# A change to a kernel

A Trainium2 kernel in raw Bass. Each change is traced through the code before it is run; then its result is given, and at the end why.

## The inputs

From the reference program:

~~~python
kernel_name = 'mk_sandwich_d1_jaxref_r8_07be8e'
~~~

The reference program's inputs, by name, type and shape:

~~~text
L0_attn_hidden_states: float32 [8, 512, 128]
L0_attn_Wq: float32 [256, 128]
L0_attn_Wk: float32 [256, 128]
L0_attn_Wv: float32 [1024, 128]
L0_attn_Wo: float32 [128, 1024]
L0_attn_g_weight: float32 [64]
L0_ffn_Wqkv: float32 [6, 128, 3072]
L0_ffn_q_scale: float32 [6, 64]
L0_ffn_k_scale: float32 [6, 64]
L0_ffn_Wo: float32 [6, 1024, 128]
L0_ffn_ln_g: float32 [6, 128]
L0_ffn_ln_b: float32 [6, 128]
L0_ffn_W1: float32 [6, 128, 682]
L0_ffn_b1: float32 [6, 682]
L0_ffn_W2: float32 [6, 341, 128]
L0_ffn_b2: float32 [6, 128]
~~~

## The kernel

This version passes the check below. Parts that the changes do not touch are left out, as marked.

~~~python
from contextlib import ExitStack
import numpy as np
import concourse.bass as bass
from concourse import mybir
F32 = mybir.dt.float32
F32R = mybir.dt.float32r
BF16 = mybir.dt.bfloat16
ACT = mybir.ActivationFunctionType
ALU = mybir.AluOpType
AX_X = mybir.AxisListType.X
NB, L, D = 8, 512, 128
DEPTH = 6
F1 = 341
FP = [(0, 114), (114, 114), (228, 113)]
EPS = 1e-5
NEG = -1.0e30
NS = 8 * NB * DEPTH
PARTS = [(0,), (1,), (2, 3)]
TWIN = np.arange(64) // 2 + 32 * (np.arange(64) % 2)
CONST = {}
CONST_COLS = 0
for _n, _w in (("ident", 128), ("cm", 128), ("om", 1), ("tri", 128), ("hsel", 64), ("hilo", 3), ("tsel", 256),
# ... lines 23 to 26 left out
KEPT = CONST["bsel"][0]
STAGED = {n: CONST[n][0] - KEPT for n in ("bsel", "mask")}
def constants():
    c = np.zeros((128, CONST_COLS), np.float32)
    def part(n):
        o, w = CONST[n]
        return c[:, o:o + w]
# ... lines 34 to 53 left out
    part("mask")[:] = np.tile(m, (1, 8))
# ... lines 55 to 65 left out
    def dims(a):
        return np.concatenate([a, a], 1)[:, TWIN]
# ... lines 68 to 72 left out
    def __init__(self):
        self.line, self.rank, self.count, self.bank, self.free = [], {}, {}, {}, {}
        self.ring, self.busy = [], {}
    def put(self, stage, *key, banks=()):
        n = self.count.get(stage, 0) + 1
        self.count[stage] = self.rank[stage, key] = n
        self.line.append((stage, key))
        for i, (at, by, of, last) in enumerate(banks):
            if at is None:
                at = self.ring.pop(0)
                self.ring.append(at)
            self.hold(at, stage, key, i)
            self.busy[at] = (by, of * (n - 1) + last)
        return n
    def hold(self, at, stage, key, i):
        self.bank[stage, key, i] = at
        self.free[stage, key, i] = self.busy.get(at)
    def keep(self, at, by, value):
        self.busy[at] = (by, value)
    def no(self, stage, *key):
        return self.rank[stage, key]
def turns(*gens):
    gens = list(gens)
    while gens:
        for g in list(gens):
            if not ahead(g):
                gens.remove(g)
def ahead(g, n=1):
    for _ in range(n):
        try:
            next(g)
        except StopIteration:
            return False
    return True
def norm_stages(o, kind, b):
    o.put("N1", kind, b, banks=[(None, "n1_act", 2, 2)])
    yield
    o.put("N2", kind, b, banks=[(None, "n2_dve", 1, 1)])
    yield
    o.put("N3", kind, b)
    yield
    rel = {"in": "in_dve", "mid": "mid_dve", "x": "xa_dve", "end": "end_dve"}[kind]
    per = 2 if kind == "x" else 1
    o.put("N4", kind, b, banks=[(None, rel, 1, 1)])
    o.keep(o.bank["N4", (kind, b), 0], rel, per * (b + 1))
def order():
    o = Order()
    o.ring = [6, 7]
    def norm(kind, b):
        rel, per = {"in": ("in_dve", 1), "mid": ("mid_dve", 1), "x": ("xa_dve", 2)}[kind]
        return [lambda: o.put("N1", kind, b, banks=[(None, "n1_act", 2, 2)]),
                lambda: (o.put("N2", kind, b, banks=[(None, "n2_dve", 1, 1)]), o.put("N3", kind, b)),
                lambda: (o.put("N4", kind, b, banks=[(None, rel, 1, 1)]), o.keep(o.bank["N4", (kind, b), 0], rel, per * (b + 1)))]
    def batch(b):
        at = {}
        def do(t, f, *a, **kw):
            at.setdefault(24 * b + t, []).append(lambda: f(*a, **kw))
# ... lines 130 to 134 left out
        for hp in range(8):
# ... lines 136 to 145 left out
        for hp in range(8):
# ... lines 147 to 170 left out
    def group(st, i, by, value):
        at = o.ring.pop(0)
        o.ring.append(at)
        o.hold(at, st, (i,), 0)
        o.busy[at] = (by, value)
        o.put(st, i)
# ... lines 177 to 193 left out
            o.put("TB", u, 1)
        elif k == 8:
            group("F5", u, "f5_dve", 2 * u + 2)
    def weights(l):
        o.put("LD", l)
    def prepare(l):
        group("WB", l, "wb_dve", l + 1)
    weights(0)
    prepare(0)
    vp = {7: (1, 0), 0: (0, 1), 1: (0, 2), 2: (0, 3), 3: (0, 4), 4: (0, 5), 5: (0, 6), 6: (0, 7)}
    for n in range(-8, NS + 9):
        u, k, m, p = n // 8, n % 8, n // 2, (n - 3) // 2
        even = n % 2 == 0
        scores, values = 0 <= m < NS // 2, 0 <= p < NS // 2
        ss = 0 <= n + 7 < NS
        if k == 0 and u % 8 == 2 and u // 8 + 1 < DEPTH:
            weights(u // 8 + 1)
        if k == 0 and u % 8 == 4 and u // 8 + 1 < DEPTH:
            prepare(u // 8 + 1)
        if even and scores:
            o.put("S1", m)
        if values:
# ... lines 216 to 251 left out
    def final(b):
        o.put("E1", b)
        yield
        yield from norm_stages(o, "end", b)
        o.put("E2", b)
        yield
        o.put("E3", b, banks=[(None, "e3_act", 1, 1)])
        yield
# ... lines 260 to 262 left out
def build(nc, xin, cst, awq, awk, awv, awo, wqkv, wo, w1, w2, vec, out):
    o = order()
    no = o.no
    with ExitStack() as ctx:
        def sb(name, shape, dt=F32, c=ctx):
            return c.enter_context(nc.sbuf_tensor(name, shape, dt))
        x1d = nc.dram_tensor("x1_scratch", (128, NB, L), F32, kind="Internal").ap()
        rootd = nc.dram_tensor("root_scratch", (2, 16, L), F32, kind="Internal").ap()
        PS = ctx.enter_context(nc.psum_tensor("PS", [128, 8, 512], F32))
        bank = [PS[:, i, :] for i in range(8)]
        X = sb("X", [128, NB, L + 1])
        C = sb("C", [128, KEPT])
        VEC = sb("VEC", [128, DEPTH, 16])
        identb = sb("identb", [128, 128], BF16)
        maskb = sb("maskb", [128, 512], BF16)
        N = [sb(f"N{i}", [128, 4, 4]) for i in range(3)]
        with ExitStack() as ca:
            WH = sb("WH", [128, 3072], F32R, ca)
            WL = sb("WL", [128, 3072], F32R, ca)
            WOA = sb("WOA", [128, 8, 128], F32, ca)
            V = sb("VA", [128, 4, 1024], F32, ca)
            AO = [sb(f"AO{i}", [128, 8, L], F32, ca) for i in range(2)]
            bselr = sb("bselr", [128, 1024], F32R, ca)
            cumt = [sb(f"cumt{i}", [128, 32], F32, ca) for i in range(2)]
            CS = [sb(f"CS{i}", [128, 4], F32, ca) for i in range(2)]
            XR = [sb(f"XR{i}", [128, L], F32, ca) for i in range(4)]
            T = [sb(f"T{i}", [128, L], F32, ca) for i in range(14)]
            SQ = [sb(f"sq{i}", [128, L], F32, ca) for i in range(5)]
            R = [sb(f"R{i}", [128, L], F32R, ca) for i in range(2)]
            XP = [(sb(f"XH{i}", [128, L], F32R, ca), sb(f"XL{i}", [128, L], F32R, ca)) for i in range(2)]
            P = [sb(f"PA{i}", [128, 2, L], F32, ca) for i in range(3)]
            QA = sb("QA", [128, 6, L], F32R, ca)
            KA = sb("KA", [128, 6, L], F32R, ca)
        W = [sb(f"W{i}", [128, 3072]) for i in range(2)]
        WO = [sb(f"WO{i}", [128, 8, 128]) for i in range(2)]
        W1 = [sb(f"W1{i}", [128, 688]) for i in range(2)]
        W2 = [sb(f"W2{i}", [128, 3, 128]) for i in range(2)]
        BI = [sb(f"BI{i}", [128, 8]) for i in range(2)]
        Q = sb("Q", [128, 8, L])
        K = sb("K", [128, 8, L])
        VV = sb("VV", [128, 4, 1024])
        AOT = sb("AOT", [128, 8, L])
        TPB = sb("TPB", [128, 5, 2, L])
        TR = [sb(f"TR{i}", [128, 2, L]) for i in range(2)]
        TP = [TPB[:, i, :, :] for i in range(4)]
        SX = [sb(f"SX{i}", [128, L]) for i in range(3)]
        SC = sb("SC", [128, 16, 2, 32])
        PP = [sb(f"PP{i}", [128, 2, 16, 32]) for i in range(2)]
        PX = [sb(f"PX{i}", [128, 16, 32]) for i in range(2)]
        MX = sb("MX", [128, 16])
        SM = sb("SM", [128, 16])
        RC = [sb(f"RC{i}", [128, 16]) for i in range(2)]
        NV = sb("NV", [128, 3, 128])
        RB = [sb(f"RB{i}", [128, 2, L]) for i in range(2)]
        XC = sb("XC", [128, L])
        H = [sb(f"H{i}", [128, L]) for i in range(3)]
        VAR = sb("VAR", [128, 4, 4])
        AOf = AO[0][:, :, :].rearrange("p a b -> p (a b)")
        Vf = V[:, :, :].rearrange("p a b -> p (a b)")
        yb, ssb, nb = bank[4], bank[5], bank[4]
        def cn(n, rows=128):
            at, w = CONST[n]
            return C[0:rows, at:at + w]
        ident, cmt = cn("ident"), cn("cm")
        class Sems(dict):
            def __missing__(self, n):
                self[n] = ctx.enter_context(nc.semaphore(n))
                return self[n]
        sem = Sems()
        class Waits:
            def __init__(self, e):
                self.e, self.seen = e, {}
            def wait_ge(self, name, value):
                if self.seen.get(name, 0) < value:
                    self.seen[name] = value
                    self.e.wait_ge(sem[name], value)
        def bk(stage, key, i=0):
            return bank[o.bank[stage, key, i]]
        def nbuf(kind, b):
            return N[{"in": 0, "mid": 1, "x": 2, "end": b % 2}[kind]]
        def nxc(kind, b):
            return TP[2 + b % 2][:, 0, :] if kind == "end" else T[{"in": 3, "mid": 4, "x": 5}[kind]][:, :]
        def nsq(kind, b):
            return SX[b % 2] if kind == "end" else SQ[0]
        def free(on, stage, key, i=0):
            f = o.free[stage, key, i]
            if f:
                on.wait_ge(f[0], f[1])
        def lb(u):
            return u // NB, u % NB
        def xready(u):
            l, b = lb(u)
            return ("f5_dve", 2 * (u - NB) + 2) if l else ("xa_dve", 16)
        def sync_program(e):
# ... lines 357 to 365 left out
            for st, key in o.line:
# ... lines 367 to 396 left out
                elif st == "NM2":
                    q, = key
                    if q > 1:
                        for n in (4 * q - 6, 4 * q - 5):
                            on.wait_ge(f"rb_in{n % 2}", 32 * (n // 2) + 32)
                    on.wait_ge("nm_dve", 4 * q + 4)
                    for c in range(4):
                        e.dma_start(rootd[q % 2, :, 128 * c:128 * c + 128], NV[32 * c:32 * c + 16, 2, :]).then_inc(sem[f"rr_in{q % 2}"], 16)
                elif st == "RB":
                    n, = key
                    q, at = n // 4, 4 * (n % 4)
                    if n > 1:
                        on.wait_ge("pr_pool", 2 * n - 2)
                    on.wait_ge(f"rr_in{q % 2}", 64 * (q // 2) + 64)
                    for s in range(2):
                        r = rootd[q % 2, at + 2 * s:at + 2 * s + 2, :].rearrange("(o w) c -> o w c", o=1)
                        e.dma_start(RB[n % 2][64 * s:64 * s + 64, :, :], r.broadcast_to([64, 2, L])).then_inc(sem[f"rb_in{n % 2}"], 16)
                elif st == "TT":
                    m, = key
                    a, z = PX[m % 2], PP[m % 2]
                    if m > 1:
                        on.wait_ge("pv_pe", 4 * m - 4)
                    on.wait_ge("tt_dve", 2 * m + 2)
                    e.dma_start(z[0:96, 1, :, :], a[32:128, :, :]).then_inc(sem[f"px_in{m % 2}"], 16)
                    e.dma_start(z[96:128, 1, :, :].rearrange("p (x c) a -> p x c a", c=4)[:, :, 0:3, :],
                                a[0:32, :, :].rearrange("p (x c) a -> p x c a", c=4)[:, :, 1:4, :]).then_inc(sem[f"px_in{m % 2}"], 16)
            for b in range(NB):
                on.wait_ge(f"y_out{b}", 16)
                on.wait_ge(f"x1_out{b}", 16)
        def tensor_program(e):
            on = Waits(e)
            def mm(dst, lhsT, rhs, start=True, stop=True, **kw):
                return e.matmul(dst, lhsT, rhs, start=start, stop=stop, **kw)
            def mm3(dst, lh, ll, rh, rl):
                mm(dst, lh, rh, True, False)
                mm(dst, lh, rl, False, False)
                return mm(dst, ll, rh, False, True)
            def spread(g, src):
                for k in range(4):
                    p = mm(g[:, 128 * k:128 * k + 128], src[:, k:k + 1].broadcast_to([128, 128]), ident)
                return p
            for st, key in o.line:
# ... lines 439 to 541 left out
                elif st == "AM":
# ... lines 543 to 545 left out
                    free(on, st, key)
                    mm(bk(st, key)[:, :], bselr[:, 128 * hp:128 * hp + 128], R[b % 2][:, :]).then_inc(sem["am_pe"], 1)
                elif st == "AO":
                    b, hp = key
# ... lines 550 to 561 left out
                    p.then_inc(sem["e3_pe"], 1)
                elif st == "WB":
                    l, = key
                    on.wait_ge("pad_pool", 1)
                    on.wait_ge("w1_in", 16 * l + 16)
                    free(on, st, key)
                    for i in range(6):
                        at = F1 * (i // 3) + FP[i % 3][0]
                        p = mm(bk(st, key)[0:114, i:i + 1], W1[l % 2][:, at:at + 114], VEC[:, l, 1:2])
                    p.then_inc(sem["wb_pe"], 1)
                elif st == "PJ":
                    i, = key
                    u, hp, w = i // 16, i // 2 % 8, i % 2
                    l, b = lb(u)
                    on.wait_ge("wqkv_in", 16 * l + 16)
                    on.wait_ge(*xready(u))
                    free(on, st, key)
                    c = slice(1024 * w + 128 * hp, 1024 * w + 128 * hp + 128)
                    mm(bk(st, key)[:, :], W[l % 2][:, c], X[:, b, 0:L]).then_inc(sem["pj_pe"], 1)
                elif st == "SS":
                    i, = key
                    if i % 8 == 0 and i:
# ... lines 584 to 590 left out
                elif st == "VP":
                    j, = key
                    u, hf, c = j // 8, j // 4 % 2, j % 4
                    l, b = lb(u)
                    on.wait_ge("wqkv_in", 16 * l + 16)
                    on.wait_ge(*xready(u))
                    free(on, st, key)
                    mm(bk(st, key)[:, :], X[:, b, 128 * c:128 * c + 128],
                       W[l % 2][:, 2048 + 512 * hf:2560 + 512 * hf]).then_inc(sem["vp_pe"], 1)
                elif st == "S1":
                    m, = key
                    if m:
                        on.wait_ge("s1_dve", 2 * m)
                    for s in range(2):
                        mm(bank[s][:, :], identb[:, :], maskb[:, :], True, False, skip_group_check=True)
                    on.wait_ge("pr_pool", 4 * m + 4)
                    for hp in range(2 * m % 8, 2 * m % 8 + 2):
                        for c in range(4):
# ... lines 609 to 641 left out
                elif st == "WO":
                    u, = key
                    l, b = lb(u)
                    on.wait_ge("wo_in", 16 * l + 16)
                    free(on, st, key)
                    on.wait_ge("pv_act", 4 * u + 4)
                    for hp in range(8):
                        p = mm(bk(st, key)[:, :], WO[l % 2][:, hp, :], AOT[:, hp, :], hp == 0, hp == 7)
                    p.then_inc(sem["wo_pe"], 1)
                elif st == "F1":
                    u, = key
                    l, b = lb(u)
                    on.wait_ge("wo_dve", 2 * u + 2)
                    free(on, st, key)
                    mm(bk(st, key)[:, :], cmt, X[:, b, 0:L]).then_inc(sem["f1_pe"], 1)
                elif st == "F2":
                    u, = key
                    on.wait_ge("f1_act", 2 * u + 1)
                    free(on, st, key)
                    for k in range(4):
# ... lines 662 to 668 left out
                elif st in ("F4g", "F4a"):
                    u, i = key[0] // 3, key[0] % 3
                    l, b = lb(u)
                    at, n = FP[i]
                    if st == "F4g":
                        at += F1
                    on.wait_ge("wb_pool", l + 1)
                    on.wait_ge("f3_dve", u + 1)
                    free(on, st, key)
                    mm(bk(st, key)[0:n, :], W1[l % 2][:, at:at + n], XC[:, :]).then_inc(sem["f4_pe"], 1)
                elif st == "F5":
                    u, = key
                    l, b = lb(u)
                    on.wait_ge(f"w2_in{l % 2}", 48 * (l // 2) + 48)
                    on.wait_ge("f4_dve", 3 * u + 3)
                    free(on, st, key)
                    for i, (at, n) in enumerate(FP):
                        p = mm(bk(st, key)[:, :], W2[l % 2][0:n, i, :], H[i][0:n, :], i == 0, i == 2)
                    p.then_inc(sem["f5_pe"], 1)
        def vector_program(e):
            on = Waits(e)
            def rsqrt(nt, at, n, name, r):
                v, x, u, w = (nt[:, i, at:at + n] for i in range(4))
                on.wait_ge(name + "_act", 2 * r)
                e.tensor_tensor(u, v, x, ALU.mult).then_inc(sem[name + "_dve"], 1)
                on.wait_ge(name + "_dve", 3 * r - 2)
                e.scalar_tensor_tensor(u, u, -0.5, x, ALU.mult, ALU.mult).then_inc(sem[name + "_dve"], 1)
                on.wait_ge(name + "_dve", 3 * r - 1)
                e.scalar_tensor_tensor(w, u, 1.5, x, ALU.add, ALU.mult).then_inc(sem[name + "_dve"], 1)
            def two_parts(w, h, key, st, name):
                r = no(st, *key)
                on.wait_ge(name + "_act", r)
                if r > 2:
                    on.wait_ge("am_pe", 8 * (r - 2))
                e.scalar_tensor_tensor(R[key[0] % 2][:, :], h[:, :], cn("hilo")[:, 2:3], w[:, :], ALU.mult,
                                       ALU.add).then_inc(sem[name + "_dve"], 1)
            def root(v, u, x, name, r):
                on.wait_ge(name.replace("2", "1") + "_act", 2 * r)
                e.tensor_tensor(u[:, :], v[:, :], x[:, :], ALU.mult).then_inc(sem[name + "_dve"], 1)
                on.wait_ge(name + "_dve", 3 * r - 2)
                e.scalar_tensor_tensor(u[:, :], u[:, :], -0.5, x[:, :], ALU.mult, ALU.mult).then_inc(sem[name + "_dve"], 1)
                on.wait_ge(name + "_dve", 3 * r - 1)
                e.scalar_tensor_tensor(x[:, :], u[:, :], 1.5, x[:, :], ALU.add, ALU.mult).then_inc(sem[name + "_dve"], 1)
# ... lines 712 to 722 left out
            for st, key in o.line:
# ... lines 724 to 795 left out
                elif st == "AZ":
                    b, = key
                    on.wait_ge("n1_act", 2 * no("N1", "mid", b))
                    on.wait_ge("n4_pe", no("N4", "mid", b))
                    e.tensor_tensor(T[6][:, :], T[4][:, :], bk("N4", ("mid", b))[:, :], ALU.mult).then_inc(sem["mid_dve"], 1)
                elif st == "AW":
                    b, = key
# ... lines 803 to 805 left out
                    on.wait_ge("n4_pe", no("N4", "x", b))
                    e.tensor_tensor(X[0:64, b, 0:L], T[5][0:64, :], g[0:64, :], ALU.mult).then_inc(sem["xa_dve"], 1)
                    e.tensor_tensor(X[64:128, b, 1:1 + L], T[5][64:128, :], g[64:128, :], ALU.mult).then_inc(sem["xa_dve"], 1)
                elif st == "E2":
                    b, = key
                    xc = TP[2 + b % 2][:, 0, :]
                    on.wait_ge("n1_act", 2 * no("N1", "end", b))
                    on.wait_ge("n4_pe", no("N4", "end", b))
                    e.tensor_tensor(xc, xc, bk("N4", ("end", b))[:, :], ALU.mult).then_inc(sem["end_dve"], 1)
                elif st == "WB":
                    l, = key
                    on.wait_ge("wb_pe", l + 1)
                    e.tensor_tensor(BI[l % 2][0:114, 0:6], bk(st, key)[0:114, 0:6], VEC[0:114, l, 2:8], ALU.add).then_inc(sem["wb_dve"], 1)
                elif st == "PJ":
                    i, = key
                    l, n, w = i // 128, i // 2, i % 2
# ... lines 822 to 824 left out
                    if n > 2:
                        on.wait_ge("ad_pool", 2 * n - 4)
                    on.wait_ge("pj_act", i + 1)
                    g = bk(st, key).rearrange("p (o c) -> p o c", o=1).broadcast_to([128, 2, 512])
                    e.scalar_tensor_tensor(TPB[:, n % 3:4 + n % 2:3 + n % 2 - n % 3, w, :], g, VEC[:, l, 9 + w:10 + w],
                                           C[:, at:at + 1024].rearrange("p (o c) -> p o c", o=2), ALU.mult,
                                           ALU.mult).then_inc(sem["pj_dve"], 1)
                elif st == "NM1":
                    q, = key
                    if q:
                        on.wait_ge("nm_dve", 4 * q)
                    on.wait_ge("ss_pe", 8 * q + 8)
                    e.tensor_scalar(NV[:, 0, :], nb[:, 0:128], 1e-24, None, ALU.max).then_inc(sem["nm_dve"], 1)
                elif st == "NM2":
                    q, = key
# ... lines 840 to 846 left out
                elif st == "S1":
# ... lines 848 to 851 left out
                    if m:
                        on.wait_ge("s1_dve", 2 * m)
                        on.wait_ge("tt_dve", 2 * m)
                    e.tensor_reduce(MX[:, :], g, AX_X, ALU.max).then_inc(sem["s1_dve"], 1)
                    on.wait_ge("s1_dve", 2 * m + 1)
                    e.tensor_tensor(sc, g, MX[:, :].rearrange("p (g o) -> p g o", o=1).broadcast_to([128, 16, 64]),
                                    ALU.subtract).then_inc(sem["s1_dve"], 1)
                elif st == "SU":
                    m, = key
                    if m > 1:
                        on.wait_ge("np_pool", m - 1)
                    on.wait_ge("s3_act", m + 1)
                    e.tensor_reduce(SM[:, :], SC[:, :, :, :].rearrange("p g x k -> p g (x k)"), AX_X, ALU.add).then_inc(sem["su_dve"], 1)
                    on.wait_ge("su_dve", 2 * m + 1)
                    e.reciprocal(RC[m % 2][:, :], SM[:, :]).then_inc(sem["su_dve"], 1)
                elif st == "TT":
                    m, = key
                    if m > 1:
                        on.wait_ge(f"px_in{m % 2}", 32 * (m // 2))
                        on.wait_ge("pv_pe", 4 * m - 4)
                    on.wait_ge("np_pool", m + 1)
                    e.transpose(PP[m % 2][:, 0, :, :], SC[:, :, 1, :]).then_inc(sem["tt_dve"], 1)
                    e.transpose(PX[m % 2][:, :, :], SC[:, :, 0, :]).then_inc(sem["tt_dve"], 1)
                elif st == "WO":
                    u, = key
                    l, b = lb(u)
                    g = bk(st, key)
                    x0, x1 = X[0:64, b, 0:L], X[64:128, b, 1:1 + L]
                    on.wait_ge("wo_pe", u + 1)
                    e.tensor_tensor(x0, g[0:64, :], x0, ALU.add).then_inc(sem["wo_dve"], 1)
                    e.tensor_tensor(x1, g[64:128, :], x1, ALU.add).then_inc(sem["wo_dve"], 1)
                elif st == "F2":
                    u, = key
                    if u:
                        on.wait_ge("f3_pe", u)
                    on.wait_ge("f2_pe", u + 1)
                    e.tensor_scalar(VAR[:, 0, :], bk(st, key)[:, 0:4], EPS, None, ALU.add).then_inc(sem["f2_dve"], 1)
                elif st == "F2n":
                    u, = key
                    v, x, t, y = (VAR[:, i, :] for i in range(4))
                    on.wait_ge("f2_act", 2 * u + 2)
                    e.tensor_tensor(t, v, x, ALU.mult).then_inc(sem["f2_dve"], 1)
                    on.wait_ge("f2_dve", 4 * u + 2)
                    e.scalar_tensor_tensor(t, t, -0.5, x, ALU.mult, ALU.mult).then_inc(sem["f2_dve"], 1)
                    on.wait_ge("f2_dve", 4 * u + 3)
                    e.scalar_tensor_tensor(y, t, 1.5, x, ALU.add, ALU.mult).then_inc(sem["f2_dve"], 1)
                elif st == "F3":
                    u, = key
                    on.wait_ge("f1_act", 2 * u + 2)
                    on.wait_ge("f3_pe", u + 1)
                    e.tensor_tensor(XC[:, :], XC[:, :], bk(st, key)[:, :], ALU.mult).then_inc(sem["f3_dve"], 1)
                elif st == "F4a":
                    u, i = key[0] // 3, key[0] % 3
                    l, n = u // NB, FP[i][1]
                    on.wait_ge("f4_act", key[0] + 1)
                    on.wait_ge("f4_pe", 2 * key[0] + 2)
                    e.scalar_tensor_tensor(H[i][0:n, :], bk(st, key)[0:n, :], BI[l % 2][0:n, i:i + 1], H[i][0:n, :], ALU.add,
                                           ALU.mult).then_inc(sem["f4_dve"], 1)
                elif st == "F5":
                    u, = key
                    l, b = lb(u)
                    g = bk(st, key)
                    x0, x1 = X[0:64, b, 0:L], X[64:128, b, 1:1 + L]
                    on.wait_ge("f5_pe", u + 1)
                    e.scalar_tensor_tensor(x0, g[0:64, :], VEC[0:64, l, 8:9], x0, ALU.add, ALU.add).then_inc(sem["f5_dve"], 1)
                    e.scalar_tensor_tensor(x1, g[64:128, :], VEC[64:128, l, 8:9], x1, ALU.add, ALU.add).then_inc(sem["f5_dve"], 1)
        def scalar_program(e):
            on = Waits(e)
            def table(name):
                e.preload_act_table_set(name)
            def ln_exp(u, v, x, power, name, r):
                e.activation(u, v, ACT.Ln).then_inc(sem[name], 1)
                on.wait_ge(name, 2 * r - 1)
                e.activation(x, u, ACT.Exp, scale=power).then_inc(sem[name], 1)
            table("natural_log_exp_and_others")
            for n in range(6):
# ... lines 928 to 930 left out
                else:
                    on.wait_ge("awv_in", 16)
                    src = AOf[:, 512 * n:512 * n + 512]
                e.copy(WH[:, 512 * n:512 * n + 512], src).then_inc(sem["aw_act"], 1)
            for st, key in o.line:
                if st == "LD":
                    l, = key
                    if l == 0:
                        on.wait_ge("xa_dve", 16)
                        for b in range(NB):
                            on.wait_ge(f"x1_out{b}", 16)
                    elif l > 1:
                        on.wait_ge("pj_pe", 128 * (l - 1))
                        on.wait_ge("vp_pe", 64 * (l - 1))
                        on.wait_ge("wo_pe", 8 * (l - 1))
                        on.wait_ge("f4_pe", 48 * (l - 1))
                        on.wait_ge("f5_pe", 8 * (l - 1))
                    e.dma_start(W[l % 2][:, :], wqkv[l]).then_inc(sem["wqkv_in"], 16)
                    e.dma_start(W1[l % 2][:, 0:2 * F1], w1[l]).then_inc(sem["w1_in"], 16)
                    e.dma_start(WO[l % 2][:, :, :], wo[l].rearrange("(c p) d -> p c d", p=128)).then_inc(sem["wo_in"], 16)
                    for i, (at, n) in enumerate(FP):
                        e.dma_start(W2[l % 2][0:n, i, :], w2[l, at:at + n, :]).then_inc(sem[f"w2_in{l % 2}"], 16)
                elif st == "AL":
                    b, = key
                    if b > 3:
                        on.wait_ge(f"x1_out{b - 4}", 16)
                        on.wait_ge("n1_pe", no("N1", "x", b - 4))
                    on.wait_ge("al_pe", b + 1)
                    e.copy(XR[b % 4][:, :], bk(st, key)[:, :]).then_inc(sem["al_act"], 1)
                elif st == "N1":
                    kind, b = key
# ... lines 962 to 964 left out
                    elif r > 1:
                        on.wait_ge("n2_pe", r - 1 if kind != "end" else no("N2", "end", b - 2))
                    on.wait_ge("n1_pe", r)
                    e.activation(nsq(kind, b)[:, :], bk(st, key)[:, :], ACT.Square).then_inc(sem["n1_act"], 1)
# ... lines 969 to 1065 left out
                elif st == "VP":
# ... lines 1067 to 1070 left out
                    on.wait_ge("vp_pe", j + 1)
                    e.copy(VV[:, c, 512 * hf:512 * hf + 512], bk(st, key)[:, :]).then_inc(sem["vp_act"], 1)
                elif st == "S3":
                    m, = key
                    on.wait_ge("s1_dve", 2 * m + 2)
                    e.activation(SC[:, :, :, :], SC[:, :, :, :], ACT.Exp).then_inc(sem["s3_act"], 1)
                elif st == "PVn":
                    p, = key
                    if p > 3:
                        on.wait_ge("wo_pe", p // 4)
                    on.wait_ge("pv_pe", 4 * p + 4)
                    e.copy(AOT[:, 2 * p % 8:2 * p % 8 + 2, :], PS[:, 2:4, :]).then_inc(sem["pv_act"], 1)
                elif st == "F1":
                    u, = key
                    if u:
                        on.wait_ge("f2_pe", u)
                        on.wait_ge("f4_pe", 6 * u)
                    on.wait_ge("f1_pe", u + 1)
                    e.activation(H[0][:, :], bk(st, key)[:, :], ACT.Square).then_inc(sem["f1_act"], 1)
                    e.copy(XC[:, :], bk(st, key)[:, :]).then_inc(sem["f1_act"], 1)
                elif st == "F2":
                    u, = key
                    on.wait_ge("f2_dve", 4 * u + 1)
                    ln_exp(VAR[:, 2, :], VAR[:, 0, :], VAR[:, 1, :], -0.5, "f2_act", u + 1)
                elif st == "F4g":
                    u, i = key[0] // 3, key[0] % 3
                    l, n = u // NB, FP[i][1]
                    if u:
                        on.wait_ge("f5_pe", u)
                    on.wait_ge("wb_dve", l + 1)
                    on.wait_ge("f4_pe", 2 * key[0] + 1)
                    e.activation(H[i][0:n, :], bk(st, key)[0:n, :], ACT.Gelu, bias=BI[l % 2][0:n, 3 + i:4 + i]).then_inc(sem["f4_act"], 1)
        def gpsimd_program(e):
            on = Waits(e)
# ... lines 1105 to 1109 left out
            for n, name in ((0, "awq_in"), (1, "awk_in")):
# ... lines 1111 to 1113 left out
                for i in range(3):
                    e.tensor_copy(dst[:, :, 16 * i:16 * i + 16], src).then_inc(sem["rep_pool"], 1)
            for st, key in o.line:
                if st == "AX":
                    b, = key
                    xh, xl = XP[b % 2]
                    on.wait_ge("ax_act", b + 1)
                    e.tensor_tensor(xl[:, :], T[3][:, :], xh[:, :].bitcast(F32), ALU.subtract).then_inc(sem["ax_pool"], 1)
                elif st == "AZ":
                    b, = key
                    on.wait_ge("mid_dve", b + 1)
                    e.tensor_tensor(XR[b % 4][:, :], XR[b % 4][:, :], T[6][:, :], ALU.add).then_inc(sem["az_pool"], 1)
                elif st == "E2":
                    b, = key
                    r = TP[b % 2][:, 1, :]
                    on.wait_ge(f"x1_in{b % 2}", 16 * (b // 2) + 16)
                    on.wait_ge("end_dve", b + 1)
                    e.tensor_tensor(r, r, TP[2 + b % 2][:, 0, :], ALU.add).then_inc(sem["e2_pool"], 1)
                elif st == "WB":
                    l, = key
                    on.wait_ge("wb_pe", l + 1)
                    e.tensor_scalar(W1[l % 2][:, 0:2 * F1], W1[l % 2][:, 0:2 * F1], VEC[:, l, 0:1], None, ALU.mult).then_inc(sem["wb_pool"], 1)
                elif st == "LD" and key[0] == 0:
                    on.wait_ge("xa_dve", 16)
                    for b in range(NB):
                        on.wait_ge(f"x1_out{b}", 16)
                    e.memset(W1[0][:, 2 * F1:688], 0.0)
                    e.memset(W1[1][:, 2 * F1:688], 0.0).then_inc(sem["pad_pool"], 1)
                elif st == "PR":
                    i, = key
                    dst = (Q, K)[i % 2][:, i // 2 % 8, :]
                    on.wait_ge("ad_pool", i + 1)
                    on.wait_ge(f"rb_in{i // 2 % 2}", 32 * (i // 4) + 32)
                    e.tensor_tensor(dst, dst, RB[i // 2 % 2][:, i % 2, :], ALU.mult).then_inc(sem["pr_pool"], 1)
                elif st == "AD":
                    i, = key
                    n, w = i // 2, i % 2
                    if n > 7:
                        on.wait_ge("s1_pe", n // 2 - 3)
                    on.wait_ge("pj_dve", i + 1)
                    on.wait_ge(f"t3_in{n % 2}", 32 * (n // 2) + 32)
                    e.tensor_tensor((Q, K)[w][:, n % 8, :], TPB[:, n % 3, w, :], TR[n % 2][:, w, :], ALU.add).then_inc(sem["ad_pool"], 1)
                elif st == "SU":
                    m, = key
                    on.wait_ge("su_dve", 2 * m + 2)
                    sc = SC[:, :, :, :].rearrange("p g x k -> p g (x k)")
                    e.tensor_tensor(sc, sc, RC[m % 2][:, :].rearrange("p (g o) -> p g o", o=1).broadcast_to([128, 16, 64]),
                                    ALU.mult).then_inc(sem["np_pool"], 1)
        block = ctx.enter_context(nc.Block())
        @block.sync
        def _(e):
            sync_program(e)
        @block.tensor
        def _(e):
            tensor_program(e)
        @block.vector
        def _(e):
            vector_program(e)
        @block.scalar
        def _(e):
            scalar_program(e)
        @block.gpsimd
        def _(e):
            gpsimd_program(e)
def kernel(**inputs):
# ... lines 1179 to 1197 left out
    wo = _np.ascontiguousarray(g["L0_attn_Wo"].T.reshape(8, 128, 128).transpose(1, 0, 2).reshape(128, 1024))
# ... lines 1199 to 1207 left out
    for name, a in data:
        a = _np.ascontiguousarray(a)
        arrays["in_" + name] = a
        args.append(nc.dram_tensor("in_" + name, a.shape, _mybir.dt.from_np(a.dtype), kind="ExternalInput").ap())
    o = nc.dram_tensor("out_0", (NB, L, D), F32, kind="ExternalOutput").ap()
# ... lines 1213 to 1216 left out
~~~

## The check

Each version is built for the chip and then run in the instruction-level simulator with its race detector on. The run must end, and the outputs must be finite and agree with the reference within bounds. A version can fail by a data race, a semaphore race, a deadlock, NaN or inf, wrong values, a read of memory that it has not written, or a refusal by the build. The simulator fills memory that was never written with NaN and refuses most reads of bytes that still belong to an earlier tile.

## Change 1, to the kernel above

~~~diff
--- before.py
+++ after.py
@@ -11,7 +11,7 @@
 NB, L, D = 8, 512, 128
 DEPTH = 6
 F1 = 341
-FP = [(0, 114), (114, 114), (228, 113)]
+FP = [(0, 128), (128, 128), (256, 85)]
 EPS = 1e-5
 NEG = -1.0e30
 NS = 8 * NB * DEPTH
@@ -194,22 +194,35 @@
             o.put("TB", u, 1)
         elif k == 8:
             group("F5", u, "f5_dve", 2 * u + 2)
-    def weights(l):
-        o.put("LD", l)
-    def prepare(l):
-        group("WB", l, "wb_dve", l + 1)
-    weights(0)
-    prepare(0)
+    turn = {}
+    def do(n, f, *a):
+        turn.setdefault(n, []).append(lambda: f(*a))
+    for l in range(DEPTH):
+        first = 64 * l
+        at = [first - 13 + c for c in range(8)] + [first - 5, first - 4, first - 1, first]
+        if l == 0:
+            at = [-8, -8, -8, -7, -7, -6, -6, -5, -5, -4, -4, -3]
+        for c in range(3):
+            do(at[0] - 2 if l else -9, o.put, "LW", 12 * l + c)
+        for c in range(12):
+            do(at[c], o.put, "WC", 12 * l + c)
+            if c < 9:
+                do(at[c], o.put, "LW", 12 * l + c + 3)
+        do(first + 1, o.put, "L1", l)
+        do(first + 3, group, "WB", l, "wb_dve", l + 1)
+        do(first + 9, o.put, "W1", l)
+        do(first + 4 if l else -9, o.put, "LO", l)
+        do(first + 9 if l else -9, o.put, "L2", l)
+    for u in range(NB * DEPTH):
+        do(8 * u - 9, o.put, "XS", u)
     vp = {7: (1, 0), 0: (0, 1), 1: (0, 2), 2: (0, 3), 3: (0, 4), 4: (0, 5), 5: (0, 6), 6: (0, 7)}
-    for n in range(-8, NS + 9):
+    for n in range(-9, NS + 9):
         u, k, m, p = n // 8, n % 8, n // 2, (n - 3) // 2
         even = n % 2 == 0
         scores, values = 0 <= m < NS // 2, 0 <= p < NS // 2
         ss = 0 <= n + 7 < NS
-        if k == 0 and u % 8 == 2 and u // 8 + 1 < DEPTH:
-            weights(u // 8 + 1)
-        if k == 0 and u % 8 == 4 and u // 8 + 1 < DEPTH:
-            prepare(u // 8 + 1)
+        for f in turn.get(n, ()):
+            f()
         if even and scores:
             o.put("S1", m)
         if values:
@@ -293,10 +306,15 @@
             P = [sb(f"PA{i}", [128, 2, L], F32, ca) for i in range(3)]
             QA = sb("QA", [128, 6, L], F32R, ca)
             KA = sb("KA", [128, 6, L], F32R, ca)
-        W = [sb(f"W{i}", [128, 3072]) for i in range(2)]
-        WO = [sb(f"WO{i}", [128, 8, 128]) for i in range(2)]
-        W1 = [sb(f"W1{i}", [128, 688]) for i in range(2)]
-        W2 = [sb(f"W2{i}", [128, 3, 128]) for i in range(2)]
+        LH = sb("LH", [128, 3072], F32R)
+        LL = sb("LL", [128, 3072], F32R)
+        WS = sb("WS", [128, 3, 256])
+        W1s = WS[:, :, :].rearrange("p a c -> p (a c)")[:, 0:2 * F1]
+        LO = sb("LO", [128, 8, 128])
+        W1H = sb("W1H", [128, 2, 384], F32R)
+        W1L = sb("W1L", [128, 2, 384], F32R)
+        W2 = sb("W2", [128, 3, 128])
+        LX = [(sb(f"LXH{i}", [128, L], F32R), sb(f"LXL{i}", [128, L], F32R)) for i in range(2)]
         BI = [sb(f"BI{i}", [128, 8]) for i in range(2)]
         Q = sb("Q", [128, 8, L])
         K = sb("K", [128, 8, L])
@@ -308,13 +326,14 @@
         SX = [sb(f"SX{i}", [128, L]) for i in range(3)]
         SC = sb("SC", [128, 16, 2, 32])
         PP = [sb(f"PP{i}", [128, 2, 16, 32]) for i in range(2)]
-        PX = [sb(f"PX{i}", [128, 16, 32]) for i in range(2)]
+        PX = sb("PX", [128, 16, 32])
         MX = sb("MX", [128, 16])
         SM = sb("SM", [128, 16])
         RC = [sb(f"RC{i}", [128, 16]) for i in range(2)]
         NV = sb("NV", [128, 3, 128])
         RB = [sb(f"RB{i}", [128, 2, L]) for i in range(2)]
-        XC = sb("XC", [128, L])
+        XCH = sb("XCH", [128, L], F32R)
+        XCL = sb("XCL", [128, L], F32R)
         H = [sb(f"H{i}", [128, L]) for i in range(3)]
         VAR = sb("VAR", [128, 4, 4])
         AOf = AO[0][:, :, :].rearrange("p a b -> p (a b)")
@@ -413,7 +432,7 @@
                         e.dma_start(RB[n % 2][64 * s:64 * s + 64, :, :], r.broadcast_to([64, 2, L])).then_inc(sem[f"rb_in{n % 2}"], 16)
                 elif st == "TT":
                     m, = key
-                    a, z = PX[m % 2], PP[m % 2]
+                    a, z = PX, PP[m % 2]
                     if m > 1:
                         on.wait_ge("pv_pe", 4 * m - 4)
                     on.wait_ge("tt_dve", 2 * m + 2)
@@ -562,22 +581,22 @@
                     p.then_inc(sem["e3_pe"], 1)
                 elif st == "WB":
                     l, = key
-                    on.wait_ge("pad_pool", 1)
                     on.wait_ge("w1_in", 16 * l + 16)
                     free(on, st, key)
                     for i in range(6):
-                        at = F1 * (i // 3) + FP[i % 3][0]
-                        p = mm(bk(st, key)[0:114, i:i + 1], W1[l % 2][:, at:at + 114], VEC[:, l, 1:2])
+                        c, n = FP[i % 3]
+                        c += F1 * (i // 3)
+                        p = mm(bk(st, key)[0:n, i:i + 1], W1s[:, c:c + n], VEC[:, l, 1:2])
                     p.then_inc(sem["wb_pe"], 1)
                 elif st == "PJ":
                     i, = key
                     u, hp, w = i // 16, i // 2 % 8, i % 2
-                    l, b = lb(u)
-                    on.wait_ge("wqkv_in", 16 * l + 16)
-                    on.wait_ge(*xready(u))
+                    xh, xl = LX[u % 2]
+                    on.wait_ge("wc_pool", 12 * (u // NB) + hp + 1)
+                    on.wait_ge("xs_pool", u + 1)
                     free(on, st, key)
                     c = slice(1024 * w + 128 * hp, 1024 * w + 128 * hp + 128)
-                    mm(bk(st, key)[:, :], W[l % 2][:, c], X[:, b, 0:L]).then_inc(sem["pj_pe"], 1)
+                    mm3(bk(st, key)[:, :], LH[:, c], LL[:, c], xh[:, :], xl[:, :]).then_inc(sem["pj_pe"], 1)
                 elif st == "SS":
                     i, = key
                     if i % 8 == 0 and i:
@@ -591,12 +610,12 @@
                 elif st == "VP":
                     j, = key
                     u, hf, c = j // 8, j // 4 % 2, j % 4
-                    l, b = lb(u)
-                    on.wait_ge("wqkv_in", 16 * l + 16)
-                    on.wait_ge(*xready(u))
-                    free(on, st, key)
-                    mm(bk(st, key)[:, :], X[:, b, 128 * c:128 * c + 128],
-                       W[l % 2][:, 2048 + 512 * hf:2560 + 512 * hf]).then_inc(sem["vp_pe"], 1)
+                    xh, xl = LX[u % 2]
+                    on.wait_ge("wc_pool", 12 * (u // NB) + 10 + 2 * hf)
+                    on.wait_ge("xs_pool", u + 1)
+                    free(on, st, key)
+                    t, w = slice(128 * c, 128 * c + 128), slice(2048 + 512 * hf, 2560 + 512 * hf)
+                    mm3(bk(st, key)[:, :], xh[:, t], xl[:, t], LH[:, w], LL[:, w]).then_inc(sem["vp_pe"], 1)
                 elif st == "S1":
                     m, = key
                     if m:
@@ -646,7 +665,7 @@
                     free(on, st, key)
                     on.wait_ge("pv_act", 4 * u + 4)
                     for hp in range(8):
-                        p = mm(bk(st, key)[:, :], WO[l % 2][:, hp, :], AOT[:, hp, :], hp == 0, hp == 7)
+                        p = mm(bk(st, key)[:, :], LO[:, hp, :], AOT[:, hp, :], hp == 0, hp == 7)
                     p.then_inc(sem["wo_pe"], 1)
                 elif st == "F1":
                     u, = key
@@ -669,21 +688,19 @@
                 elif st in ("F4g", "F4a"):
                     u, i = key[0] // 3, key[0] % 3
                     l, b = lb(u)
-                    at, n = FP[i]
-                    if st == "F4g":
-                        at += F1
-                    on.wait_ge("wb_pool", l + 1)
-                    on.wait_ge("f3_dve", u + 1)
-                    free(on, st, key)
-                    mm(bk(st, key)[0:n, :], W1[l % 2][:, at:at + n], XC[:, :]).then_inc(sem["f4_pe"], 1)
+                    on.wait_ge("w1_pool", l + 1)
+                    on.wait_ge("xc_pool", u + 1)
+                    free(on, st, key)
+                    w, c = int(st == "F4g"), slice(128 * i, 128 * i + 128)
+                    mm3(bk(st, key)[:, :], W1H[:, w, c], W1L[:, w, c], XCH[:, :], XCL[:, :]).then_inc(sem["f4_pe"], 1)
                 elif st == "F5":
                     u, = key
                     l, b = lb(u)
-                    on.wait_ge(f"w2_in{l % 2}", 48 * (l // 2) + 48)
+                    on.wait_ge("w2_in", 48 * l + 48)
                     on.wait_ge("f4_dve", 3 * u + 3)
                     free(on, st, key)
                     for i, (at, n) in enumerate(FP):
-                        p = mm(bk(st, key)[:, :], W2[l % 2][0:n, i, :], H[i][0:n, :], i == 0, i == 2)
+                        p = mm(bk(st, key)[:, :], W2[0:n, i, :], H[i][0:n, :], i == 0, i == 2)
                     p.then_inc(sem["f5_pe"], 1)
         def vector_program(e):
             on = Waits(e)
@@ -815,7 +832,7 @@
                 elif st == "WB":
                     l, = key
                     on.wait_ge("wb_pe", l + 1)
-                    e.tensor_tensor(BI[l % 2][0:114, 0:6], bk(st, key)[0:114, 0:6], VEC[0:114, l, 2:8], ALU.add).then_inc(sem["wb_dve"], 1)
+                    e.tensor_tensor(BI[l % 2][:, 0:6], bk(st, key)[:, 0:6], VEC[:, l, 2:8], ALU.add).then_inc(sem["wb_dve"], 1)
                 elif st == "PJ":
                     i, = key
                     l, n, w = i // 128, i // 2, i % 2
@@ -866,12 +883,13 @@
                     e.reciprocal(RC[m % 2][:, :], SM[:, :]).then_inc(sem["su_dve"], 1)
                 elif st == "TT":
                     m, = key
+                    if m:
+                        on.wait_ge(f"px_in{(m - 1) % 2}", 32 * ((m - 1) // 2) + 32)
                     if m > 1:
-                        on.wait_ge(f"px_in{m % 2}", 32 * (m // 2))
                         on.wait_ge("pv_pe", 4 * m - 4)
                     on.wait_ge("np_pool", m + 1)
                     e.transpose(PP[m % 2][:, 0, :, :], SC[:, :, 1, :]).then_inc(sem["tt_dve"], 1)
-                    e.transpose(PX[m % 2][:, :, :], SC[:, :, 0, :]).then_inc(sem["tt_dve"], 1)
+                    e.transpose(PX[:, :, :], SC[:, :, 0, :]).then_inc(sem["tt_dve"], 1)
                 elif st == "WO":
                     u, = key
                     l, b = lb(u)
@@ -899,7 +917,7 @@
                     u, = key
                     on.wait_ge("f1_act", 2 * u + 2)
                     on.wait_ge("f3_pe", u + 1)
-                    e.tensor_tensor(XC[:, :], XC[:, :], bk(st, key)[:, :], ALU.mult).then_inc(sem["f3_dve"], 1)
+                    e.tensor_tensor(H[2][:, :], H[1][:, :], bk(st, key)[:, :], ALU.mult).then_inc(sem["f3_dve"], 1)
                 elif st == "F4a":
                     u, i = key[0] // 3, key[0] % 3
                     l, n = u // NB, FP[i][1]
@@ -933,23 +951,76 @@
                     src = AOf[:, 512 * n:512 * n + 512]
                 e.copy(WH[:, 512 * n:512 * n + 512], src).then_inc(sem["aw_act"], 1)
             for st, key in o.line:
-                if st == "LD":
-                    l, = key
-                    if l == 0:
+                if st == "LW":
+                    i, = key
+                    l, c = i // 12, i % 12
+                    if i == 0:
                         on.wait_ge("xa_dve", 16)
                         for b in range(NB):
                             on.wait_ge(f"x1_out{b}", 16)
-                    elif l > 1:
-                        on.wait_ge("pj_pe", 128 * (l - 1))
-                        on.wait_ge("vp_pe", 64 * (l - 1))
-                        on.wait_ge("wo_pe", 8 * (l - 1))
-                        on.wait_ge("f4_pe", 48 * (l - 1))
-                        on.wait_ge("f5_pe", 8 * (l - 1))
-                    e.dma_start(W[l % 2][:, :], wqkv[l]).then_inc(sem["wqkv_in"], 16)
-                    e.dma_start(W1[l % 2][:, 0:2 * F1], w1[l]).then_inc(sem["w1_in"], 16)
-                    e.dma_start(WO[l % 2][:, :, :], wo[l].rearrange("(c p) d -> p c d", p=128)).then_inc(sem["wo_in"], 16)
+                    elif c < 3:
+                        on.wait_ge("w1_pool", l)
+                    else:
+                        on.wait_ge("wc_pool", i - 2)
+                    if c < 8:
+                        src = wqkv[l][:, 0:2048].rearrange("p (w c) -> p w c", w=2)[:, :, 128 * c:128 * c + 128]
+                        dst = WS[:, i % 3, :].rearrange("p (w c) -> p w c", w=2)
+                    else:
+                        src, dst = wqkv[l][:, 256 * c:256 * c + 256], WS[:, i % 3, :]
+                    e.dma_start(dst, src).then_inc(sem[f"ws_in{i % 3}"], 16)
+                elif st == "L1":
+                    l, = key
+                    on.wait_ge("wc_pool", 12 * l + 12)
+                    e.dma_start(W1s, w1[l]).then_inc(sem["w1_in"], 16)
+                elif st == "LO":
+                    l, = key
+                    if l:
+                        on.wait_ge("wo_pe", 8 * l)
+                    else:
+                        on.wait_ge("xa_dve", 16)
+                    e.dma_start(LO[:, :, :], wo[l].rearrange("(c p) d -> p c d", p=128)).then_inc(sem["wo_in"], 16)
+                elif st == "L2":
+                    l, = key
+                    if l:
+                        on.wait_ge("f5_pe", 8 * l)
+                    else:
+                        on.wait_ge("xa_dve", 16)
                     for i, (at, n) in enumerate(FP):
-                        e.dma_start(W2[l % 2][0:n, i, :], w2[l, at:at + n, :]).then_inc(sem[f"w2_in{l % 2}"], 16)
+                        e.dma_start(W2[0:n, i, :], w2[l, at:at + n, :]).then_inc(sem["w2_in"], 16)
+                elif st == "WC":
+                    i, = key
+                    l, c = i // 12, i % 12
+                    if l:
+                        if c < 8:
+                            on.wait_ge("pj_pe", 128 * l - 14 + 2 * c)
+                        else:
+                            on.wait_ge("vp_pe", 64 * l - 4 * (c < 10))
+                    on.wait_ge(f"ws_in{i % 3}", 16 * (i // 3) + 16)
+                    if c < 8:
+                        dst = LH[:, 0:2048].rearrange("p (w c) -> p w c", w=2)[:, :, 128 * c:128 * c + 128]
+                        src = WS[:, i % 3, :].rearrange("p (w c) -> p w c", w=2)
+                    else:
+                        dst, src = LH[:, 256 * c:256 * c + 256], WS[:, i % 3, :]
+                    e.copy(dst, src).then_inc(sem["wc_act"], 1)
+                elif st == "W1":
+                    l, = key
+                    if l:
+                        on.wait_ge("f4_pe", 48 * l)
+                    on.wait_ge("wb_pool", l + 1)
+                    e.copy(W1H[:, :, 0:F1], W1s.rearrange("p (w c) -> p w c", w=2)).then_inc(sem["w1_act"], 1)
+                elif st == "XS":
+                    u, = key
+                    if u > 1:
+                        on.wait_ge("pj_pe", 16 * (u - 1))
+                        on.wait_ge("vp_pe", 8 * (u - 1))
+                    on.wait_ge(*xready(u))
+                    e.copy(LX[u % 2][0][:, :], X[:, u % NB, 0:L]).then_inc(sem["xs_act"], 1)
+                elif st == "F3":
+                    u, = key
+                    if u:
+                        on.wait_ge("f4_pe", 6 * u)
+                    on.wait_ge("f3_dve", u + 1)
+                    e.copy(XCH[:, :], H[2][:, :]).then_inc(sem["xc_act"], 1)
                 elif st == "AL":
                     b, = key
                     if b > 3:
@@ -1087,7 +1158,7 @@
                         on.wait_ge("f4_pe", 6 * u)
                     on.wait_ge("f1_pe", u + 1)
                     e.activation(H[0][:, :], bk(st, key)[:, :], ACT.Square).then_inc(sem["f1_act"], 1)
-                    e.copy(XC[:, :], bk(st, key)[:, :]).then_inc(sem["f1_act"], 1)
+                    e.copy(H[1][:, :], bk(st, key)[:, :]).then_inc(sem["f1_act"], 1)
                 elif st == "F2":
                     u, = key
                     on.wait_ge("f2_dve", 4 * u + 1)
@@ -1097,6 +1168,7 @@
                     l, n = u // NB, FP[i][1]
                     if u:
                         on.wait_ge("f5_pe", u)
+                    on.wait_ge("xc_pool", u + 1)
                     on.wait_ge("wb_dve", l + 1)
                     on.wait_ge("f4_pe", 2 * key[0] + 1)
                     e.activation(H[i][0:n, :], bk(st, key)[0:n, :], ACT.Gelu, bias=BI[l % 2][0:n, 3 + i:4 + i]).then_inc(sem["f4_act"], 1)
@@ -1132,19 +1204,35 @@
                 elif st == "WB":
                     l, = key
                     on.wait_ge("wb_pe", l + 1)
-                    e.tensor_scalar(W1[l % 2][:, 0:2 * F1], W1[l % 2][:, 0:2 * F1], VEC[:, l, 0:1], None, ALU.mult).then_inc(sem["wb_pool"], 1)
-                elif st == "LD" and key[0] == 0:
-                    on.wait_ge("xa_dve", 16)
-                    for b in range(NB):
-                        on.wait_ge(f"x1_out{b}", 16)
-                    e.memset(W1[0][:, 2 * F1:688], 0.0)
-                    e.memset(W1[1][:, 2 * F1:688], 0.0).then_inc(sem["pad_pool"], 1)
-                elif st == "PR":
+                    e.tensor_scalar(W1s, W1s, VEC[:, l, 0:1], None, ALU.mult).then_inc(sem["wb_pool"], 1)
+                elif st == "W1":
+                    l, = key
+                    if l == 0:
+                        for z in (W1H, W1L):
+                            e.memset(z[:, :, F1:384].bitcast(F32), 0.0)
+                    on.wait_ge("w1_act", l + 1)
+                    e.tensor_tensor(W1L[:, :, 0:F1], W1s.rearrange("p (w c) -> p w c", w=2), W1H[:, :, 0:F1].bitcast(F32),
+                                    ALU.subtract).then_inc(sem["w1_pool"], 1)
+                elif st == "WC":
                     i, = key
-                    dst = (Q, K)[i % 2][:, i // 2 % 8, :]
-                    on.wait_ge("ad_pool", i + 1)
-                    on.wait_ge(f"rb_in{i // 2 % 2}", 32 * (i // 4) + 32)
-                    e.tensor_tensor(dst, dst, RB[i // 2 % 2][:, i % 2, :], ALU.mult).then_inc(sem["pr_pool"], 1)
+                    c = i % 12
+                    if c < 8:
+                        hi, lo = (z[:, 0:2048].rearrange("p (w c) -> p w c", w=2)[:, :, 128 * c:128 * c + 128] for z in (LH, LL))
+                        src = WS[:, i % 3, :].rearrange("p (w c) -> p w c", w=2)
+                    else:
+                        hi, lo, src = LH[:, 256 * c:256 * c + 256], LL[:, 256 * c:256 * c + 256], WS[:, i % 3, :]
+                    on.wait_ge("wc_act", i + 1)
+                    e.tensor_tensor(lo, src, hi.bitcast(F32), ALU.subtract).then_inc(sem["wc_pool"], 1)
+                elif st == "XS":
+                    u, = key
+                    b = u % NB
+                    xh, xl = LX[u % 2]
+                    on.wait_ge("xs_act", u + 1)
+                    e.tensor_tensor(xl[:, :], X[:, b, 0:L], xh[:, :].bitcast(F32), ALU.subtract).then_inc(sem["xs_pool"], 1)
+                elif st == "F3":
+                    u, = key
+                    on.wait_ge("xc_act", u + 1)
+                    e.tensor_tensor(XCL[:, :], H[2][:, :], XCH[:, :].bitcast(F32), ALU.subtract).then_inc(sem["xc_pool"], 1)
                 elif st == "AD":
                     i, = key
                     n, w = i // 2, i % 2
~~~

### Trace

1. Hunks in order.
- `FP` becomes (0,128),(128,128),(256,85).
- `order`: `weights`/`prepare` (stage LD) are replaced by the `turn` table with stages LW, WC, L1, WB, W1, LO, L2, XS; the loop starts at n = -9.
- SBUF: `W`, `WO`, `W1`, `W2` pairs, the `PX` pair and `XC` go; `LH`, `LL`, `WS`, `LO`, `W1H`, `W1L`, `W2`, `LX`, one `PX`, `XCH`, `XCL` come.
- Sync TT: `a` is the single `PX`.
- Tensor: WB uses `W1s` with n rows; PJ, VP, F4 become `mm3`; WO and F5 use single buffers.
- Vector: WB reads 128 rows; TT waits on the previous `px_in`; F3 writes `H[2]` from `H[1]`.
- Scalar: LD goes; LW, L1, LO, L2, WC, W1, XS, F3 come; F1 copies to `H[1]`; F4g waits on `xc_pool`.
- GpSimd: WB scales `W1s`; the LD branch with `pad_pool` and the PR branch are taken out; W1, WC, XS, F3 come.

2. Space. Removed per partition: 24576 (W) + 8192 (WO) + 5504 (W1) + 3072 (W2) + 2048 (one PX) + 2048 (XC) = 45440 bytes. Added: 24576 (LH, LL) + 3072 (WS) + 4096 (LO) + 6144 (W1H, W1L) + 1536 (W2) + 8192 (LX) + 4096 (XCH, XCL) = 51712. Growth is 6272 bytes. The total needs `KEPT`, whose table in `constants`' neighbourhood is left out, so it cannot be formed and no finding rests on it.

3. Weight staging, layer 0. LW 0, 1, 2 are put at n = -9 and start on `xa_dve` 16 and every `x1_out`, so the reused phase A bytes are finished with. At n = -8 come WC 0, LW 3, WC 1, LW 4, WC 2, LW 5. Does LW 3 overwrite slot 0 too early? Its wait is `on.wait_ge("wc_pool", i - 2)`, that is 1, and GpSimd's WC 0 gives that after reading slot 0. The scalar copy WC 0 was finished before it by `wc_act` 1. No cycle: GpSimd's WC 0 needs only `wc_act` 1, which needs `ws_in0` 16, from LW 0.
For i = 11 the wait is `ws_in2` 16*3+16 = 64, the fourth load of slot 2 (2, 5, 8, 11). Each slot has one load in flight, so its count is unambiguous.

4. Layer 1. LW 12, 13, 14 wait for `w1_pool` 1, so `W1s` (an alias of `WS`) has been read by both W1 stages. WC 12 waits for `pj_pe` 128-14 = 114: PJ matmuls 0 to 113 are over, which includes hp = 0 of u = 7 (indices 112 and 113). The overwritten columns are hp 0 of both halves, so that count fits. For c = 8, `vp_pe` 60 covers j up to 59, the hf = 0 matmuls of u = 7. The reuse of LH is held, and LL is written only after `wc_act`.

5. XS. Slot u%2 waits for `pj_pe` 16(u-1) and `vp_pe` 8(u-1), covering u-2. The first is at n = -9 for u = 0 on `xa_dve` 16; `LX` low is written by GpSimd after `xs_act`. PJ waits for `xs_pool`. Each operand has its producer and is fp32r on both sides of `mm3`.

6. PX as one buffer. Vector TT for m waits on `px_in{(m-1)%2}` at 32((m-1)//2)+32: for m = 1, `px_in0` 32; for m = 2, `px_in1` 32; for m = 3, `px_in0` 64. That is both DMAs of m-1, the previous readers. Closed by that line. It also covers the old wait for m-2 through m-1's own chain.

7. F1 to F4 chain. `H[1]` gets the centred value, `H[2]` the product, `XCH`/`XCL` the split. F4g waits on `xc_pool` u+1 before writing H[0..2], so H[2] has been read by both F3 stages. Next unit's F1 waits on `f4_pe` 6u, but is H[1] still read by F5 of u-1? F1's wait on `f2_pe` u and `f4_pe` says nothing of F5. The existing F1 already writes `H[0]`; whether bank release in `order`'s hidden lines or a wait in the left-out F1 neighbours supplies F5's order is not visible: between F4a and F5 the stage spacing is unprinted. This stays open, and it is late.

8. WB reads. Columns 2 and 5 of the bank get 85 rows, while vector now reads `[:, 0:6]` over 128. Rows 85 to 127 of those columns hold older bank content, and only BI rows below n are used afterwards. A value there does not reach an output unless the check objects to reading it. This is put at n = 3.

9. Removed GpSimd block. The old text had a PR branch with waits on `ad_pool` i+1 and `rb_in`, then `e.tensor_tensor(dst, dst, RB...)` and `.then_inc(sem["pr_pool"], 1)`. In the new text, does any branch carry it again? The loop after the change reads AX, AZ, E2, WB, W1, WC, XS, F3, AD, SU. The GpSimd lines that are left out stand before this loop and are not altered. No added hunk on vector, scalar, tensor or sync names `pr_pool` as an increment.

10. Who still waits on it? Tensor S1 is unchanged: `on.wait_ge("pr_pool", 4 * m + 4)`, for m = 0 a value of 4, for m = 1 a value of 8, for the last m = 191 a value of 768. Sync RB: `if n > 1: on.wait_ge("pr_pool", 2 * n - 2)`, for n = 2 a value of 2. `Sems.__missing__` makes the semaphore on demand, so the build does not stop over a name that nobody increments.

11. Could a left-out vector or scalar line raise `pr_pool`? The passing kernel's increment stood in the removed branch, one per i, matching 4 per m (two head pairs, Q and K). Any second source would have broken the meaning of that count, and no such line is added. So the count stays at 0.

12. Running it forward: at n = 0, S1 m = 0 is put. TensorE issues the two mask matmuls, then waits for `pr_pool` >= 4. GpSimd goes past the PR keys without an instruction, continues with AD until `s1_pe` is needed, and stops. Sync stops at RB n = 2. Vector S1 then lacks its scores. The wait comes before WB's bank read at n = 3 and before any F1 of the sandwich. Nothing orders its way out; the normalisation by `RB` is also gone, but no value reaches an output.

13. Weighing. The missing increment of `pr_pool` is certain on every schedule and is met at the first S1. The open points, F1 against F5 on H[1] and the partial bank read, lie behind it, and the space total is not decidable. The forecast is that the run hangs with TensorE waiting at S1, m = 0, and sync at RB, n = 2.

Verdict before the run: it deadlocks (chance of passing: 3 in 100).

### Result

The version deadlocked.

~~~text
DeadlockException: Deadlock detected!
simulate(): machine quiescent with 48 timeline(s) still parked — deadlock:
  core 0 I-127: parked on SemWait { wait: SyncWait { sync_type: semaphore, id: 126, ant_name: Some("pr_pool"), wait_mode: sem_ge_imm, wait_value: Some(2), wait_reg: None }, receive_overhead_ns: 0 }
  core 0 I-46689: parked on SemWait { wait: SyncWait { sync_type: semaphore, id: 186, ant_name: Some("s1_pe"), wait_mode: sem_ge_imm, wait_value: Some(1), wait_reg: None }, receive_overhead_ns: 7 }
  core 0 I-55703: parked on SemWait { wait: SyncWait { sync_type: semaphore, id: 122, ant_name: Some("nm_dve"), wait_mode: sem_ge_imm, wait_value: Some(5), wait_reg: None }, receive_overhead_ns: 8 }
  core 0 I-61612: parked on SemWait { wait: SyncWait { sync_type: semaphore, id: 120, ant_name: Some("t3_in1"), wait_mode: sem_ge_imm, wait_value: Some(128), wait_reg: None }, receive_overhead_ns: 35 }
[cut]
~~~

## Trying a fix

Steps 9 to 12 found it: the GpSimd PR branch is gone. `pr_pool` value 2 is sync RB at n = 2; `s1_pe` value 1 matches GpSimd AD at n = 8. The message is cut before any TensorE wait on `pr_pool`. The repair restores multiplication and increment together.

~~~diff
--- before.py
+++ after.py
@@ -1234,4 +1234,10 @@
                     on.wait_ge("xc_act", u + 1)
                     e.tensor_tensor(XCL[:, :], H[2][:, :], XCH[:, :].bitcast(F32), ALU.subtract).then_inc(sem["xc_pool"], 1)
+                elif st == "PR":
+                    i, = key
+                    dst = (Q, K)[i % 2][:, i // 2 % 8, :]
+                    on.wait_ge("ad_pool", i + 1)
+                    on.wait_ge(f"rb_in{i // 2 % 2}", 32 * (i // 4) + 32)
+                    e.tensor_tensor(dst, dst, RB[i // 2 % 2][:, i % 2, :], ALU.mult).then_inc(sem["pr_pool"], 1)
                 elif st == "AD":
                     i, = key
~~~

Each PR key again scales its Q or K head pair and adds one to `pr_pool`, so RB n = 2 and S1 m = 0 can proceed. No tile is added, and the build already fitted. What may now show is the WB read of rows 85 to 127 in columns 2 and 5, or a left-out packing of the biases. F1 against F5 on `H[1]` is likely ordered by TensorE's queue and `f1_pe`. A pass is more likely than not. Chance of passing: 82 in 100.

The patched version passed the check.

The run confirms that the lost branch was the fault; the patched version was not run on a chip. The patch cures it by restoring the `RB` multiply with its count, and gives up nothing of the change. One reading in the try is false: "`s1_pe` value 1 matches GpSimd AD at n = 8". AD at n = 7 comes first and needs `t3_in1` at 128, a value the message shows unmet.

## Why change 1 failed

The deciding rule comes from the code: a `wait_ge` for a count of one or more, on a semaphore that starts at zero and that nothing increments, is never met, and `Sems.__missing__` lets such a name build. Before the change, the PR branch gave one count per head pair of Q or K, after the multiply. A chip would hang too: the Trainium skill's page on debugging hangs lists unsatisfiable semaphore waits as a cause (not run).

The trace in hindsight. The forecast was right, and by the real cause. TensorE's own wait is not in the printed part of the message. One clause of step 12 is false: GpSimd does not continue with AD until `s1_pe` is needed, since it cannot pass AD at n = 7. The wait on `s1_pe` for 1 is likely VectorE's S1 for m = 0, in left-out lines. The verdict does not rest on it. The recounts hold: 45440 bytes removed, 51712 added, `pj_pe` 114, `vp_pe` 60, and 768 for m = 191.

Step 7 left `H[1]` against F5 open because order lines are left out; it did not weigh the printed `on.wait_ge("f1_pe", u + 1)`. The patched version keeps that code, the partial bank read of step 8 and the space growth of step 2, so these do not fail the simulator's check. Step 11 rested partly on inference about left-out lines.

To carry over. When a change rewrites neighbouring branches of an engine's stage loop, list each removed branch's increment and search for the waits that remain on it, on every engine. Where semaphores are made on first use, as here, a name without a producer still builds, and an engine that waits on it for one or more then hangs.
